# A change to a kernel

A Trainium2 kernel in raw Bass. Each change is traced through the code before it is run; then its result is given, and at the end why.

## The inputs

From the reference program:

~~~python
kernel_name = 'mk_prb_d2_jaxref_r8_6e8930'
~~~

The reference program's inputs, by name, type and shape:

~~~text
L0_attn_x: float32 [4, 512, 128]
L0_attn_wq: float32 [128, 128]
L0_attn_wk: float32 [128, 128]
L0_attn_wv: float32 [128, 128]
L0_attn_wa: float32 [128, 256]
L0_attn_wg: float32 [128, 128]
L0_attn_wo: float32 [128, 128]
L0_attn_rms_scale: float32 [128]
L0_ffn_wqkv: float32 [24, 128]
L0_ffn_w1: float32 [8, 704, 128]
L0_ffn_w2: float32 [8, 128, 352]
L1_attn_A_log: float32 [128, 16]
L1_attn_B_mat: float32 [128, 16]
L1_attn_C_mat: float32 [128, 16]
L1_attn_D_vec: float32 [128]
L1_attn_W_dt: float32 [128, 128]
L1_attn_b_dt: float32 [128]
L1_ffn_router_w: float32 [128, 64]
L1_ffn_router_b: float32 [64]
L1_ffn_w1: float32 [64, 128, 32]
L1_ffn_b1: float32 [64, 32]
L1_ffn_w2: float32 [64, 32, 128]
L1_ffn_b2: float32 [64, 128]
L1_ffn_sw1: float32 [2, 128, 256]
L1_ffn_sb1: float32 [2, 256]
L1_ffn_sw2: float32 [2, 256, 128]
L1_ffn_sb2: float32 [2, 128]
~~~

## The kernel

This version passes the check below. Parts that the changes do not touch are left out, as marked.

~~~python
import math
from contextlib import ExitStack
import concourse.bass as bass
from concourse import mybir
ALU = mybir.AluOpType
ACT = mybir.ActivationFunctionType
AX = mybir.AxisListType.X
F32 = mybir.dt.float32
F32R = mybir.dt.float32r
BF16 = mybir.dt.bfloat16
P = 128
TB = 512
# ... lines 13 to 16 left out
class Chain:
    def __init__(self, eng, sem, at=0):
        self.eng, self.sem, self.base, self.n = eng, sem, at, 0
    def __call__(self, ins):
        ins.then_inc(self.sem, 1)
        self.n += 1
        self.wait()
    def wait(self):
        self.eng.wait_ge(self.sem, self.base + self.n)
def program(nc, x, wq, wk, wv, wa, wg, wo, rms_scale, wqkv, w1, w2, A_log, B_mat, C_mat, D_vec, W_dt, b_dt,
            router_w, router_b, rw1, rb1, rw2, rb2, sw1, sb1, sw2, sb2, out):
    NB, T, D = x.shape
    NTOK = NB * T
    NT = NTOK // P
    TPB = TB // P
    E0, F2, _ = w1.shape
    F = F2 // 2
    FT = [(s, min(P, F - s)) for s in range(0, F, P)]
    NF = len(FT)
# ... lines 36 to 43 left out
    NTILE = NTOK * TOPK // P + E0 - 1
# ... lines 45 to 47 left out
    assert D == P and T == TB and NS == NG and E0 == 2 * NB and NF == 3
# ... lines 49 to 52 left out
    normed = nc.dram_tensor("normed", (NTOK, D), F32).ap()
    parts = nc.dram_tensor("parts", (NTOK * TOPK + NTILE * P, D), F32).ap()
    with ExitStack() as ctx:
# ... lines 56 to 61 left out
        ones = sb("ones", [P, TB])
# ... lines 63 to 78 left out
        def here():
            return (nc.sbuf_base + 31) // 32 * 32
        def over(base, limit):
            offset = base
            def place(name, shape, dt=F32):
                nonlocal offset
                t = nc.alloc_sbuf_tensor_at(name, shape, dt, offset=offset)
                offset += (math.prod(shape[1:]) * 4 + 31) // 32 * 32
                assert offset <= limit, (name, offset, limit)
                return t
            return place
        res = sb("res", [P, NT, P])
        base = here()
        xn_tok = sb("xn_tok", [P, NT, P])
        held = over(base, nc.sbuf_base)
# ... lines 94 to 100 stand in the diff
        xn_hi = sb("xn_hi", [P, NTOK], F32R)
        xn_lo = sb("xn_lo", [P, NTOK], F32R)
        in_tiles = over(base, nc.sbuf_base)
        xt_hi = [in_tiles(f"xt_hi_{r}", [P, P], F32R) for r in range(TRING)]
        xt_lo = [in_tiles(f"xt_lo_{r}", [P, P], F32R) for r in range(TRING)]
        t_sil = [in_tiles(f"t_sil_{r}", [P, F]) for r in range(2)]
        t_hid = [in_tiles(f"t_hid_{r}", [P, NF * P]) for r in range(TRING)]
        t_hid_t = [in_tiles(f"t_hid_t_{r}", [P, NF * P]) for r in range(2)]
        t_out = [in_tiles(f"t_out_{r}", [P, P]) for r in range(ORING)]
        slot_hot = over(base, nc.sbuf_base)("slot_hot", [P, NSEL, P])
        base = here()
        xr_hi = sb("xr_hi", [P, NTOK], F32R)
        xr_lo = sb("xr_lo", [P, NTOK], F32R)
        both = over(base, nc.sbuf_base)("both", [P, NT, TOPK, P])
        turning = over(base, nc.sbuf_base)
        turn_k = [turning(f"turn_k_{r}", [P, TB]) for r in range(2)]
        turn_th = [turning(f"turn_th_{r}", [P, TB]) for r in range(2)]
        turn_sin, turn_cos, turn_two = (turning(f"turn_{n}", [P, TB]) for n in ("sin", "cos", "two"))
        theta_mask = turning("theta_mask", [P, TB])
        stats = sb("stats", [P, NT, 6])
        mv = sb("mv", [P, NT, 2])
        nrm = sb("nrm", [P, 6, NT])
        qkv = sb("qkv", [P, NT, 3 * E0])
        base = here()
        pair = sb("pair", [P, NT, E0 * E0])
        held = over(base, nc.sbuf_base)
        kept += [held(f"kept_{n}", [P, TB]) for n in range(4, 6)]
        base = here()
        pair2 = sb("pair2", [P, NT, E0 * E0])
        held = over(base, nc.sbuf_base)
        kept += [held(f"kept_{n}", [P, TB]) for n in range(6, 8)]
        proj_raw = over(base, nc.sbuf_base)("proj_raw", [P, 6, P])
# ... lines 133 to 143 left out
        slot, slot_n, slot_p, slot_w = (sb(f"slot_{n}", [P, TOPK, NT]) for n in ("at", "n", "p", "w"))
        per_e = sb("per_e", [P, 5, E0])
        per_t = sb("per_t", [P, 4, NT])
        counts = sb("counts", [1, 2, NTILE])
        above = sb("above", [1, NTILE, E0])
        tile_e = sb("tile_e", [1, NTILE], mybir.dt.int32)
        base = here()
        at_all = sb("at_all", [P, 12, TB])
        at = {n: at_all[:, i, :] for i, n in enumerate((
# ... lines 153 to 163 stand in the diff
        sw1_lo = shared("sw1_lo", [P, ES, HS], F32R)
        sw2_sb = shared("sw2_sb", [P, NSH, P])
        sel = nc.alloc_sbuf_tensor_at("sel", [P, NG * P], BF16, offset=base + 4 * TB * 4)
        base = here()
        w_hi = sb("w_hi", [P, E0, F2], F32R)
        w_lo = sb("w_lo", [P, E0, F2], F32R)
        w_out = sb("w_out", [P, E0, NF, P])
        later = over(base, nc.sbuf_base)
        DECS = 3
        dec = [later(f"dec_{j}", [P, NTOK]) for j in range(DECS)]
        state = [later(f"state_{k}", [P, NTOK // 2]) for k in range(4)]
        hid = later("hid", [P, 2, NF, TB])
        sil = later("sil", [P, 2, TB])
        base = here()
        dt_t = sb("dt_t", [P, NTOK])
        win_t = sb("win_t", [P, NTOK])
        cw_b2 = sb("cw_b2", [E1, 2, TB])
        cw_hl = sb("cw_hl", [P, NTOK], F32R)
        first = over(base, nc.sbuf_base)
        rows = first("rows", [P, NT, D])
        proj_hi = first("proj_hi", [P, 6, P], F32R)
        proj_lo = first("proj_lo", [P, 6, P], F32R)
        wo_sb = first("wo_sb", [P, P])
        lower = first("lower", [P, P])
        upto = first("upto", [P, E0, NT])
        place = first("place", [P, E0, NT])
        later_base = base + 16 * 1024
# ... lines 191 to 196 stand in the diff
        u_t = xr_tok[:].rearrange("p a b -> p (a b)")
        y_t = xn_tok[:].rearrange("p a b -> p (a b)")
        sel_now = [sb(f"sel_now_{j}", [P, P], F32R) for j in range(2)]
        g_raw1 = [sb(f"g_raw1_{j}", [P, GE, H1]) for j in range(2)]
        g_hi = [sb(f"g_hi_{j}", [P, P], F32R) for j in range(2)]
        g_lo = [sb(f"g_lo_{j}", [P, P], F32R) for j in range(2)]
        g_w2 = [sb(f"g_w2_{j}", [P, P]) for j in range(2)]
        psum = ctx.enter_context(nc.psum_tensor("psum", [P, 8, TB], F32))
        ps = [psum[:, n, :] for n in range(8)]
        x_in = [sem(f"x_in{b}") for b in range(NB)]
# ... lines 207 to 210 left out
        dve_own, act_own, pool_own = sem("dve_own"), sem("act_own"), sem("pool_own")
        out_done = sem("out_done")
        consts_ready = sem("consts_ready")
        var_ready, root_ready, rms_ready = sem("var_ready"), sem("root_ready"), sem("rms_ready")
        tok_ready = sem("tok_ready")
        small_turned, small_hi, small_copied = sem("small_turned"), sem("small_hi"), sem("small_copied")
        weights_split = sem("weights_split")
        turned, hi_ready, lo_ready = sem("turned"), sem("hi_ready"), sem("lo_ready")
        qkv_t_made, qkv_t_copied = sem("qkv_t_made"), sem("qkv_t_copied")
        qkv_made, qkv_copied = sem("qkv_made"), sem("qkv_copied")
        r0_arg, r0_exp = sem("r0_arg"), sem("r0_exp")
        e_turned, e_copied, e_taken = sem("e_turned"), sem("e_copied"), sem("e_taken")
# ... lines 223 to 230 left out
        both_in = [sem(f"both_in{b}") for b in range(NB)]
        fr_pe, fr_act, fr_dve = sem("fr_pe"), sem("fr_act"), sem("fr_dve")
# ... lines 233 to 248 left out
        def blk(buf, b):
            return buf[:, b * TB:(b + 1) * TB]
        act_passed, pool_passed = sem("act_passed"), sem("pool_passed")
        NBLK = NB
        STEPS = 24
        BLOCKS = range(NB)
        def counted(steps, ops):
            table, total = {}, 0
            for name, b in steps:
# ... lines 258 to 272 stand in the diff
        FR_BESIDE = {-2: [("sign", 0), ("sign", 1)], -1: [("turn", 0)], 0: [("turn", 1)], 3: [("tan_a", 2)], 4: [("tan_b", 2)],
# ... lines 274 to 281 stand in the diff
        BACK_AT = (0, 9, 19, 28)
        BACK_STEPS = {"whole": 0, "rest": 1, "wrap": 2, "sin": 3, "double": 4, "spin": 5, "fall_i": 6, "fall_r": 7,
                      "sum": 8, "wo": 9, "add": 10}
        BACK_OPS = {"whole": 1, "rest": 1, "wrap": 3, "spin": 2, "fall_i": 2, "fall_r": 2, "sum": 3, "add": 1}
        def beside(n, names):
            return [(name, b) for b, first in enumerate(BACK_AT) for name in names if first + BACK_STEPS[name] == n]
        BK_DVE = counted([what for n in range(NTILE + 3) for what in beside(n, BACK_OPS)], BACK_OPS)
        BACK_ACT = {"sin": 3, "double": 2}
        BK_ACT = counted([what for n in range(NTILE + 3) for what in beside(n, BACK_ACT)], BACK_ACT)
# ... lines 291 to 297 left out
        HALF = NTOK // 2
        SCANS = 2 * GPI
        softplus_bufs = [[at[n] for n in names] for names in (
            ("s0", "s1", "q"), ("m2", "decay", "mag"), ("k", "kv", "ar"), ("ai", "neg", "sq"))]
# ... lines 302 to 304 left out
        def _(sp):
            def load_expert(e, j):
                for half in range(2):
                    r0 = half * F
                    sp.dma_start(e_raw1[j][:, half * NF:half * NF + 2, :],
                                 w1[e, r0:r0 + 2 * P, :].rearrange("... (c p) d -> ... p c d", p=P)
                                 ).then_inc(e_in[j], 16)
                    sp.dma_start(e_raw1[j][0:FT[2][1], half * NF + 2, :],
                                 w1[e, r0 + 2 * P:r0 + F, :]).then_inc(e_in[j], 16)
                sp.dma_start(e_raw2[j][:, :], w2[e, :, :]).then_inc(e_in[j], 16)
# ... lines 315 to 323 left out
            for b in range(NB):
# ... lines 325 to 342 left out
            for e in range(2, E0):
                sp.wait_ge(e_turned, 2 * (e - 2) + 2)
                load_expert(e, e % 2)
                if e == 3:
                    sp.wait_ge(tok_ready, NT)
                    sp.dma_start(normed.rearrange("(c p) d -> p c d", p=P), rows[:, :, :]).then_inc(normed_out, 16)
# ... lines 349 to 355 left out
            sp.wait_ge(fr_dve, max(FR_DVE.values()))
# ... lines 357 to 361 left out
            parts_v = parts[NTILE * P:NTILE * P + NTOK * TOPK, :].rearrange("(c p k) d -> p c (k d)", p=P, k=TOPK)
            for b in range(NB):
# ... lines 364 to 372 left out
            for b in range(NB):
# ... lines 374 to 376 left out
            sp.wait_ge(out_done, 16 * NB)
        @block.gpsimd
        def _(pool):
            own = Chain(pool, pool_own)
            own(pool.memset(ident[:, :], 0.0))
            own(pool.affine_select(out=ident[:, :], in_=ident[:, :], compare_op=ALU.not_equal, fill=1.0,
                                   base=0, pattern=[[-1, P]], channel_multiplier=1))
# ... lines 384 to 387 left out
            own(pool.memset(w_out[:, :, NF - 1, :], 0.0))
            pool.nop().then_inc(consts_ready, 1)
            own(pool.memset(lower[:, :], 1.0))
            own(pool.affine_select(out=lower[:, :], in_=lower[:, :], compare_op=ALU.is_gt, fill=0.0,
                                   base=0, pattern=[[1, P]], channel_multiplier=-1))
            own(pool.iota(numbers[:, 0:NTILE], [[P, NTILE]], base=0, channel_multiplier=1))
            own(pool.tensor_copy(spare[:, :], numbers[:, 0:NTILE]))
            own(pool.iota(numbers[:, :], [[1, P]], base=0, channel_multiplier=0))
            own(pool.tensor_copy(lane[:, :], numbers[:, :]))
            for k in range(TOPK):
                own(pool.iota(numbers[:, 0:NT], [[P * TOPK, NT]], base=NTILE * P + k, channel_multiplier=TOPK))
                own(pool.tensor_copy(part_no[:, k, :], numbers[:, 0:NT]))
            pool.nop().then_inc(consts_ready, 1)
            def split(src, hi, lo):
                own(pool.tensor_scalar(hi, src, 1.0, 0.0, ALU.mult, ALU.add))
                own(pool.tensor_tensor(lo, src, hi.bitcast(F32), ALU.subtract))
            pool.wait_ge(proj_in, 16 * 6)
# ... lines 405 to 410 stand in the diff
            pool.nop().then_inc(pads_ready, 1)
            def fetch(n):
                if n >= XRING:
                    pool.wait_ge(x_turned, n - XRING + 1)
                pool.indirect_dma_start(
                    out=x_tile[n % XRING][:, :], out_offset=None, in_=normed,
                    in_offset=bass.IndirectOffsetOnAxis(ap=token[:, n:n + 1], axis=0)).then_inc(x_tile_in[n % XRING], 16)
            pool.wait_ge(normed_out, 16)
# ... lines 419 to 426 left out
            def prepare(n):
# ... lines 428 to 432 left out
                if n == 29:
                    split(sw1_raw[:, :, :], sw1_hi[:, :, :], sw1_lo[:, :, :])
                    pool.nop().then_inc(weights_split, 1)
                if n == 31:
                    own(pool.memset(sel[:, :], 0.0))
                if n in (33, 35):
                    own(pool.affine_select(out=sel_v, in_=sel_v, compare_op=ALU.not_equal, fill=1.0,
                                           base=-E1 * ((n - 33) // 2), pattern=[[-1, E1], [0, H1]],
# ... lines 441 to 454 left out
            for j in range(DECS):
                own(pool.memset(dec[j][:, :].rearrange("p (b t) -> p b t", t=TB)[:, :, 0:1], 0.0))
# ... lines 457 to 490 left out
        def _(act):
            act.wait_ge(var_ready, 1)
            act.activation(nrm[:, 1, :], nrm[:, 0, :], ACT.Sqrt).then_inc(root_ready, 1)
            own = Chain(act, act_own)
            act.wait_ge(small_turned, 1)
            own(act.activation(vec_t[:, :], ps[7][:, 0:N_VEC], ACT.Copy))
            own(act.activation(turn_hi[:, 0, 0:3 * E0], ps[7][:, P:P + 3 * E0], ACT.Copy))
            own(act.activation(turn_hi[:, 1, :], ps[7][:, 2 * P:3 * P], ACT.Copy))
            act.nop().then_inc(small_hi, 1)
            act.wait_ge(var_ready, 2)
            act.activation(nrm[:, 4, :], nrm[:, 3, :], ACT.Sqrt).then_inc(root_ready, 1)
            for b in range(NBLK):
                act.wait_ge(turned, b + 1)
                act.activation(blk(xn_hi, b), ps[b][:, :], ACT.Copy).then_inc(hi_ready, 1)
            def copy_expert(e):
                act.wait_ge(e_turned, 2 * e + 1)
                act.activation(w_hi[:, e, :].rearrange("p (n f) -> p n f", f=F), psum[:, 6:8, 0:F], ACT.Copy
                               ).then_inc(e_copied, 1)
                act.wait_ge(e_turned, 2 * e + 2)
                own(act.activation(w_out[:, e, 0:2, :], ps[5][:, 0:2 * P].rearrange("p (c d) -> p c d", d=P),
                                   ACT.Copy))
                own(act.activation(w_out[0:FT[2][1], e, 2, :], ps[5][0:FT[2][1], 2 * P:3 * P], ACT.Copy))
                act.nop().then_inc(e_copied, 1)
# ... lines 514 to 562 stand in the diff
                step(act.activation(t2[b], ps[FR_BANK["g", b]][:, :], ACT.Silu))
                if b == 0:
                    leave_key(2)
                    leave_key(3)
            for b in LATE:
                step(act.activation(t3[b], held["ar"][b], ACT.Abs))
            def angle(b):
                step = Chain(act, fr_act, FR_ACT["angle", b] - 2)
                act.wait_ge(fr_dve, FR_DVE["tan_b", b])
                step(act.activation(held["decay"][b], held["decay"][b], ACT.Sigmoid))
                step(act.activation(t1[b], t1[b], ACT.Arctan))
            def attention(name, b):
                step = Chain(act, back_act, BK_ACT[name, b] - BACK_ACT[name])
                th, k = turn_th[b % 2][:, :], turn_k[b % 2][:, :]
                if name == "sin":
                    act.wait_ge(back_dve, BK_DVE["wrap", b])
                    step(act.activation(turn_cos[:, :], th, ACT.Abs))
                    step(act.activation(turn_sin[:, :], th, ACT.Sin, scale=math.pi))
                    step(act.activation(k, turn_cos[:, :], ACT.Sin, scale=-math.pi, bias=half_pi[:, 0:1]))
                else:
                    step(act.activation(th, turn_sin[:, :], ACT.Square))
                    step(act.activation(turn_cos[:, :], th, ACT.Copy, scale=-2.0, bias=1.0))
            def copy_x(n):
# ... lines 586 to 588 left out
                act.activation(xt_hi[n % TRING][:, :], ps[X_BANK][:, 0:P], ACT.Copy).then_inc(x_hi_ready, 1)
            def tile_silu(n):
# ... lines 591 to 593 left out
                act.activation(t_sil[n % 2][:, :], ps[H0_BANKS[n % 2][0]][:, 0:F], ACT.Silu).then_inc(sil_ready, 1)
            def copy_hidden(n):
# ... lines 596 to 598 left out
                act.activation(t_hid_t[n % 2][:, :], ps[H_BANK][:, 0:NF * P], ACT.Copy).then_inc(h_copied, 1)
            act.wait_ge(table_ready, 1)
            def weigh_out(n):
# ... lines 602 to 604 left out
                act.activation(t_out[n % ORING][:, :], ps[O_BANK][:, 0:P], ACT.Copy,
                               scale=weight[:, n:n + 1]).then_inc(o_out, 1)
# ... lines 607 to 623 left out
            own(act.activation(ssm_a[:, :], ssm_raw[:, 0, :], ACT.Exp))
            own(act.activation(ssm_a[:, :], ssm_a[:, :], ACT.Copy, scale=-1.0))
            act.activation(warm[:, 0:1], half_pi[:, :], ACT.Sqrt)
            act.wait_ge(var_ready, 3)
            act.activation(nrm[:, 1, :], nrm[:, 0, :], ACT.Sqrt).then_inc(root_ready, 1)
            act.activation(warm[:, 1:2], half_pi[:, :], ACT.Exp)
            for b in range(NBLK):
                act.wait_ge(turned, 2 * NBLK + b + 1)
                own(act.activation(blk(u_t, b), ps[b][:, :], ACT.Copy))
                act.activation(blk(xn_hi, b), blk(u_t, b), ACT.Copy).then_inc(hi_ready, 1)
            for b in range(NBLK):
                act.wait_ge(dt_made, b + 1)
                own(act.activation(blk(dt_t, b), ps[4 + b][:, :], ACT.Identity, bias=vec_t[:, V_BDT:V_BDT + 1]))
                act.nop().then_inc(dt_left, 1)
            def copy_cw(b):
                act.wait_ge(cw_turned, b + 1)
                act.activation(blk(cw_hl, b), ps[b % 2][:, :], ACT.Copy)
                if b >= 2:
                    act.wait_ge(b2_used, b - 1)
                act.activation(cw_b2[:, b % 2, :], ps[b % 2][0:E1, :], ACT.Copy).then_inc(cw_copied, 1)
            def decay(n):
                if n >= DECS:
                    act.wait_ge(scanned, 2 * (n - DECS) + 2)
                act.activation(dec[n % DECS][:, :].rearrange("p (b t) -> p b t", t=TB)[:, :, 1:TB],
                               dt_t[:, :].rearrange("p (b t) -> p b t", t=TB)[:, :, 1:TB], ACT.Exp,
                               scale=ssm_a[:, n:n + 1]).then_inc(decay_ready, 1)
            for c in range(NSH * NBLK):
                k, tb = divmod(c, NBLK)
                if c in range(NBLK):
                    own(act.activation(softplus_bufs[c][0][:, :], blk(dt_t, c), ACT.Abs))
                if c == AHEAD_OF_CW:
                    act.wait_ge(r1_arg, 1)
                    act.activation(pair[:, :, :], pair[:, :, :], ACT.Exp).then_inc(r1_exp, 1)
                    for b in range(NBLK):
                        e = softplus_bufs[b][0]
                        own(act.activation(e[:, :], e[:, :], ACT.Exp, scale=-1.0))
# ... lines 660 to 671 left out
            def silu(c):
# ... lines 673 to 677 left out
            for i in range(NG // GPI):
                for c in range(i * GSTEPS, (i + 1) * GSTEPS):
                    silu(c)
                    if c == 1:
                        act.wait_ge(win_ready, NBLK)
                        for n in range(GPI):
                            decay(n)
                if i < NG // GPI - 1:
                    for j in range(GPI):
                        decay((i + 1) * GPI + j)
        @block.vector
        def _(dve):
            own = Chain(dve, dve_own)
            def norm_stats(layer, done=0):
# ... lines 692 to 701 left out
                own(dve.tensor_scalar(nrm[:, 0, :], mv[:, :, 1], LN_EPS, None, ALU.add))
# ... lines 703 to 705 left out
            own(dve.reciprocal(nrm[:, 2, :], nrm[:, 1, :]))
            own(dve.tensor_tensor(nrm[:, 3, :], mv[:, :, 1], nrm[:, 2, :], ALU.mult))
            own(dve.tensor_tensor(nrm[:, 3, :], nrm[:, 3, :], nrm[:, 2, :], ALU.mult))
            own(dve.tensor_scalar(nrm[:, 3, :], nrm[:, 3, :], RMS_EPS, None, ALU.add))
            dve.nop().then_inc(var_ready, 1)
            for t in range(NT):
                dve.tensor_scalar(rows[:, t, :], res[:, t, :], mv[:, t, 0:1], nrm[:, 2, t:t + 1],
                                  ALU.subtract, ALU.mult).then_inc(tok_ready, 1)
# ... lines 714 to 721 left out
            for b in range(NBLK):
                dve.wait_ge(hi_ready, b + 1)
                dve.tensor_tensor(blk(xn_lo, b), ps[b][:, :], blk(xn_hi, b).bitcast(F32), ALU.subtract
                                  ).then_inc(lo_ready, 1)
# ... lines 726 to 732 left out
            pr = pair[:, :, :].rearrange("p t (e j) -> p t e j", j=E0)
# ... lines 734 to 739 left out
            dve.nop().then_inc(r0_arg, 1)
            dve.wait_ge(root_ready, 2)
            own(dve.reciprocal(nrm[:, 5, :], nrm[:, 4, :]))
            dve.nop().then_inc(rms_ready, 1)
            dve.wait_ge(r0_exp, 1)
# ... lines 745 to 755 left out
            dve.nop().then_inc(r0_arg, 1)
# ... lines 757 to 763 left out
            dve.wait_ge(r0_exp, 2)
# ... lines 765 to 768 left out
            for b in range(NBLK):
                dve.wait_ge(hi_ready, NBLK + b + 1)
                dve.scalar_tensor_tensor(blk(xr_lo, b), ps[1 + b][:, :], vec_t[:, V_RMS:V_RMS + 1],
                                         blk(xr_hi, b).bitcast(F32), ALU.mult, ALU.subtract).then_inc(lo_ready, 1)
# ... lines 773 to 824 left out
            step = Chain(dve, fr_dve)
            half = [slice(0, TB // 2), slice(TB // 2, TB)]
            def key_value(b):
                dve.wait_ge(fr_pe, FR_PE["v", b])
                dve.wait_ge(fr_act, FR_ACT["k", b])
                step(dve.tensor_tensor(held["kv"][b], ps[FR_BANK["v", b]][:, :], held["kv"][b], ALU.mult))
            def square(b):
                dve.wait_ge(fr_act, FR_ACT["ai", b])
                step(dve.tensor_tensor(t1[b], t1[b], held["decay"][b], ALU.add))
                step(dve.tensor_scalar(t1[b], t1[b], 2.0 ** -110, 2.0 ** 117, ALU.max, ALU.min))
            def turn_part(name, b):
                step = Chain(dve, fr_dve, FR_DVE[name, b] - FR_OPS[name])
                den = t3[b] if b in LATE else held["q"][b]
                if name == "tan_a":
                    dve.wait_ge(fr_act, max(FR_ACT["sqrt", b], FR_ACT["abs", b]))
                    step(dve.tensor_tensor(den, den, held["decay"][b], ALU.add))
                    step(dve.reciprocal(t1[b][:, half[0]], den[:, half[0]]))
                if name == "tan_b":
                    step(dve.reciprocal(t1[b][:, half[1]], den[:, half[1]]))
                    step(dve.tensor_tensor(t1[b], held["ai"][b], t1[b], ALU.mult))
                if name == "sign":
                    step(dve.tensor_scalar(t2[b], held["ar"][b], 0.0, -2.0, ALU.is_lt, ALU.mult))
                    step(dve.tensor_scalar(t3[b], t2[b], 1.0, 1.0 / math.pi, ALU.add, ALU.mult))
                if name == "turn":
                    dve.wait_ge(fr_act, FR_ACT["angle", b])
                    step(dve.tensor_tensor(t1[b], t1[b], t3[b], ALU.mult))
# ... lines 851 to 858 stand in the diff
            turn_part("tan_b", 0)
            dve.wait_ge(table_made, 1)
            slot_part, slot_weight = (ps[1][:, n * NTILE:(n + 1) * NTILE] for n in range(2))
            own(dve.tensor_tensor(part[:, :], slot_part, spare[:, :], ALU.max))
            own(dve.tensor_scalar(token_f[:, :], slot_part, -float(NTILE * P), 0.0, ALU.add, ALU.max))
            own(dve.tensor_scalar(token_f[:, :], token_f[:, :], 0.5, -0.25, ALU.mult, ALU.add))
# ... lines 865 to 870 stand in the diff
            key_value(2)
            key_value(3)
            for b in BLOCKS:
                dve.wait_ge(fr_pe, FR_PE["q", b])
                dve.wait_ge(fr_act, FR_ACT["silu", b])
                step(dve.tensor_tensor(held["q"][b], ps[FR_BANK["q", b]][:, :], t2[b], ALU.mult))
            def attention(name, b):
                step = Chain(dve, back_dve, BK_DVE[name, b] - BACK_OPS[name])
                th, k = turn_th[b % 2][:, :], turn_k[b % 2][:, :]
                kv, q, ar, ai, decay = (held[n][b] for n in ("kv", "q", "ar", "ai", "decay"))
                sin, cos, two = turn_sin[:, :], turn_cos[:, :], turn_two[:, :]
                if name == "whole":
                    step(dve.tensor_tensor_scan(k, ones[:, :], ar, 0.0, ALU.mult, ALU.add))
                if name == "rest":
                    step(dve.tensor_tensor_scan(th, ones[:, :], ai, 0.0, ALU.mult, ALU.add))
                if name == "wrap":
                    step(dve.tensor_scalar(ar, k, ROUND_INT, ROUND_INT, ALU.add, ALU.subtract))
                    step(dve.tensor_tensor(k, k, ar, ALU.subtract))
                    step(dve.tensor_tensor(th, k, th, ALU.add))
                if name == "spin":
                    dve.wait_ge(back_act, BK_ACT["double", b])
                    step(dve.scalar_tensor_tensor(two, sin, 2.0, k, ALU.mult, ALU.mult))
                    step(dve.tensor_tensor(k, kv, cos, ALU.mult))
                if name == "fall_i":
                    step(dve.tensor_tensor(sin, kv, two, ALU.mult))
                    step(dve.tensor_tensor_scan(ai, decay, sin, 0.0, ALU.mult, ALU.add))
                if name == "fall_r":
                    step(dve.tensor_tensor_scan(ar, decay, k, 0.0, ALU.mult, ALU.add))
                    step(dve.tensor_tensor(ar, ar, cos, ALU.mult))
                if name == "sum":
                    step(dve.tensor_tensor(ai, ai, two, ALU.mult))
                    step(dve.tensor_tensor(ar, ar, ai, ALU.add))
                    step(dve.tensor_tensor(kv, ar, q, ALU.mult))
# ... lines 904 to 911 left out
            def gate(n):
# ... lines 913 to 915 left out
                dve.tensor_tensor(t_hid[n % TRING][:, 0:F], t_sil[n % 2][:, :], ps[H0_BANKS[n % 2][1]][:, 0:F],
# ... lines 917 to 943 left out
            own(dve.reciprocal(nrm[:, 2, :], nrm[:, 1, :]))
            for t in range(NT):
                dve.tensor_scalar(xn_tok[:, t, :], res[:, t, :], mv[:, t, 0:1], nrm[:, 2, t:t + 1],
                                  ALU.subtract, ALU.mult).then_inc(tok_ready, 1)
            for b in range(NBLK):
                dve.wait_ge(hi_ready, 2 * NBLK + b + 1)
                dve.tensor_tensor(blk(xn_lo, b), blk(u_t, b), blk(xn_hi, b).bitcast(F32), ALU.subtract
                                  ).then_inc(lo_ready, 1)
# ... lines 952 to 970 left out
            own(dve.tensor_tensor(pair[:, :, :], logits, top[:, :, 0:1].to_broadcast([P, NT, E1]), ALU.subtract))
            dve.nop().then_inc(r1_arg, 1)
            dve.wait_ge(r1_exp, 1)
            own(dve.tensor_tensor(pair[:, :, :], pair[:, :, :], pair2[:, :, :], ALU.mult))
            own(dve.tensor_reduce(rrow[:, 0, :], pair[:, :, :], AX, ALU.add))
            own(dve.reciprocal(rrow[:, 1, :], rrow[:, 0, :]))
            dve.wait_ge(turned, 3 * NBLK)
            for n in range(2):
                own(dve.tensor_tensor(xn_tok[:, :, n * E1:(n + 1) * E1], pair[:, :, :],
                                      rrow[:, 1, :, None].to_broadcast([P, NT, E1]), ALU.mult))
            dve.nop().then_inc(cw_ready, 1)
            def split_cw(b):
                dve.wait_ge(cw_copied, b + 1)
                low = cw_hl[E1:P, b * TB:(b + 1) * TB]
                own(dve.tensor_tensor(low, ps[b % 2][E1:P, :], low.bitcast(F32), ALU.subtract))
                dve.nop().then_inc(cw_split, 1)
            def softplus(b):
# ... lines 988 to 994 left out
                own(dve.scalar_tensor_tensor(blk(dt_t, b), blk(dt_t, b), 0.0, l[:, :], ALU.max, ALU.add))
                own(dve.tensor_tensor(blk(win_t, b), blk(dt_t, b), blk(u_t, b), ALU.mult))
# ... lines 997 to 1037 left out
            for b in range(NBLK):
                own(dve.scalar_tensor_tensor(blk(y_t, b), ps[4 + b][:, :], sb2_sum[:, 0:1], blk(y_t, b),
# ... lines 1040 to 1046 left out
        def _(pe):
            pe.wait_ge(consts_ready, 1)
            pe.wait_ge(turn_in, 16 * 8)
            pe.transpose(ps[7][:, 0:N_VEC], vec_raw[:, :], ident[0:N_VEC, 0:N_VEC])
            pe.transpose(ps[7][:, P:P + 3 * E0], turn_raw[0:3 * E0, 0, :], ident[0:3 * E0, 0:3 * E0])
            pe.transpose(ps[7][:, 2 * P:3 * P], turn_raw[:, 1, :], ident[:, :]).then_inc(small_turned, 1)
            def turn_tiles(src, bank, first):
                for t in range(NT):
                    pe.wait_ge(tok_ready, first + t + 1)
                    ins = pe.transpose(ps[bank + t // TPB][:, (t % TPB) * P:(t % TPB + 1) * P], src[:, t, 0:D], ident[:, :])
# ... lines 1057 to 1063 stand in the diff
                    pe.wait_ge(e_copied, 3 * e)
                for half in range(2):
                    for n, (f0, m) in enumerate(FT):
                        ins = pe.matmul(ps[6 + half][:, f0:f0 + m], e_raw1[j][0:m, half * NF + n, :],
                                        ident[0:m, 0:m], start=n == 0, stop=n == NF - 1, skip_group_check=True)
                ins.then_inc(e_turned, 1)
# ... lines 1070 to 1082 stand in the diff
                product(pe, ps[b][0:3 * E0, :], turn_hi[:, 0, 0:3 * E0], turn_lo[:, 0, 0:3 * E0],
                        blk(xn_hi, b), blk(xn_lo, b)).then_inc(qkv_t_made, 1)
            for t in range(NT):
                pe.wait_ge(qkv_t_copied, t // TPB + 1)
# ... lines 1087 to 1103 stand in the diff
                if bank in held_by:
                    other = held_by[bank]
                    if other[0] == "v":
                        pe.wait_ge(fr_dve, FR_DVE["kv", other[1]])
                    elif other[0] == "q":
                        pe.wait_ge(fr_dve, FR_DVE["q", other[1]])
                    elif other[0] == "g":
# ... lines 1111 to 1122 stand in the diff
                    ins = pe.matmul(ps[ATT_BANK][:, n * P:(n + 1) * P], held["kv"][b][:, n * P:(n + 1) * P],
                                    wo_sb[:, :], start=True, stop=True)
                ins.then_inc(back_pe, 1)
            def expert_of(n):
                return bass.ds(pe.value_load(tile_e[0:1, n:n + 1], min_val=0, max_val=E0 - 1), 1)
            def turn_x(n):
                pe.wait_ge(x_tile_in[n % XRING], 16 * (n // XRING + 1))
                if n >= 1:
                    pe.wait_ge(x_lo_ready, n)
                pe.transpose(ps[X_BANK][:, 0:P], x_tile[n % XRING][:, 0:D], ident[:, :]).then_inc(x_turned, 1)
            def hidden(n):
# ... lines 1134 to 1137 left out
                half = [slice(0, F), slice(F, F2)]
                acc = [ps[b][:, 0:F] for b in H0_BANKS[n % 2]]
# ... lines 1140 to 1149 left out
            def turn_hidden(n):
# ... lines 1151 to 1153 left out
                for c in range(NF):
                    ins = pe.transpose(ps[H_BANK][:, c * P:(c + 1) * P], t_hid[n % TRING][:, c * P:(c + 1) * P],
                                       ident[:, :])
                ins.then_inc(h_turned, 1)
            def output(n):
                e = expert_of(n)
                pe.wait_ge(h_copied, n + 1)
                if n >= 1:
                    pe.wait_ge(o_out, n)
                for c in range(NF):
                    ins = pe.matmul(ps[O_BANK][:, 0:P], t_hid_t[n % 2][:, c * P:(c + 1) * P],
# ... lines 1165 to 1182 stand in the diff
            pe.wait_ge(fr_act, FR_ACT["silu", NB - 1])
            pe.wait_ge(pads_ready, 1)
            for n in range(-2, NTILE + 3):
                if n + 2 < NTILE:
                    turn_x(n + 2)
                if 0 <= n < NTILE:
                    hidden(n)
                if 0 <= n - 2 < NTILE:
                    turn_hidden(n - 2)
# ... lines 1192 to 1195 left out
            turn_tiles(xn_tok, 0, 2 * NT)
            pe.wait_ge(weights_split, 2)
            pe.wait_ge(late_in, 16 * 8)
            for b in range(NBLK):
                pe.wait_ge(hi_ready, 2 * NBLK + b + 1)
                pe.wait_ge(lo_ready, 2 * NBLK + b + 1)
                product(pe, ps[b][0:E1, :], rout_hi[:, :], rout_lo[:, :], blk(xn_hi, b), blk(xn_lo, b)
                        ).then_inc(lg_made, 1)
            for b in range(NBLK):
# ... lines 1205 to 1210 left out
                product(pe, ps[4 + b][:, :], turn_hi[:, 1, :], turn_lo[:, 1, :], blk(xn_hi, b), blk(xn_lo, b)
                        ).then_inc(dt_made, 1)
            def shared_in(c):
# ... lines 1214 to 1217 left out
                product(pe, ps[2 + c % 2][:, :], sw1_hi[:, e, n * P:(n + 1) * P], sw1_lo[:, e, n * P:(n + 1) * P],
                        blk(xn_hi, tb), blk(xn_lo, tb)).then_inc(sh_made, 1)
# ... lines 1220 to 1226 left out
            def turn_cw(b):
# ... lines 1228 to 1231 left out
                for n in range(TPB):
                    ins = pe.transpose(ps[b % 2][:, n * P:(n + 1) * P], xn_tok[:, b * TPB + n, :], ident[:, :])
# ... lines 1234 to 1254 left out
            def expert_in(c):
# ... lines 1256 to 1261 left out
                product(pe, ps[c % 2][:, :], g_hi[j][:, :], g_lo[j][:, :], blk(xn_hi, tb), blk(xn_lo, tb)
# ... lines 1263 to 1265 left out
                pe.matmul(ps[2 + c % 2][:, :], sel_now[j][:, :], blk(cw_hl, tb), start=True, stop=True
# ... lines 1267 to 1288 left out
            for b in range(NBLK):
                pe.wait_ge(sum_ready, b + 1)
                for n in range(TPB):
                    ins = pe.transpose(ps[b][:, n * P:(n + 1) * P], y_t[:, b * TB + n * P:b * TB + (n + 1) * P],
# ... lines 1293 to 1315 left out
~~~

## The check

Each version is built for the chip and then run in the instruction-level simulator with its race detector on. The run must end, and the outputs must be finite and agree with the reference within bounds. A version can fail by a data race, a semaphore race, a deadlock, NaN or inf, wrong values, a read of memory that it has not written, or a refusal by the build. The simulator fills memory that was never written with NaN and refuses most reads of bytes that still belong to an earlier tile.

## Change 1, to the kernel above

~~~diff
--- before.py
+++ after.py
@@ -94,7 +94,8 @@
         kept = [held(f"kept_{n}", [P, TB]) for n in range(4)]
         base = here()
         xr_tok = sb("xr_tok", [P, NT, P])
-        qkv_t = over(base, nc.sbuf_base)("qkv_t", [3 * E0, NTOK])
+        staged = over(base, nc.sbuf_base)
+        e_raw1 = [staged(f"e_raw1_{j}", [P, 2 * NF, P]) for j in range(2)]
         loaded = over(base, nc.sbuf_base)
         x_tile = [loaded(f"x_tile_{r}", [P, D]) for r in range(XRING)]
         base = here()
@@ -153,11 +154,10 @@
             "k", "kv", "ar", "ai", "sq", "m2", "mag", "decay", "neg", "q", "s0", "s1"))}
         kept = [a[:, :] for a in kept] + list(at.values())
         held = {n: kept[i * NB:(i + 1) * NB] for i, n in enumerate(("kv", "q", "ar", "ai", "decay"))}
-        staged = over(base, nc.sbuf_base)
-        e_raw1 = [staged(f"e_raw1_{j}", [P, 2 * NF, P]) for j in range(2)]
-        e_raw2 = [staged(f"e_raw2_{j}", [P, F]) for j in range(2)]
         base = here()
         for_front = sb("for_front", [P, 6, TB])
+        staged = over(base + 4 * TB * 4, nc.sbuf_base)
+        e_raw2 = [staged(f"e_raw2_{j}", [P, F]) for j in range(2)]
         shared = over(base, nc.sbuf_base)
         sw1_raw = shared("sw1_raw", [P, ES, HS])
         sw1_hi = shared("sw1_hi", [P, ES, HS], F32R)
@@ -191,6 +191,7 @@
         tile_hot = nc.alloc_sbuf_tensor_at("tile_hot", [P, NSEL, 2, NTILE], F32, offset=later_base)
         front_2 = nc.alloc_sbuf_tensor_at("front_2", [P, 6, TB], F32, offset=later_base)
         assert later_base + 6 * TB * 4 <= nc.sbuf_base
+        qkv_t = over(later_base, nc.sbuf_base)("qkv_t", [3 * E0, NTOK])
         t1 = [for_front[:, b, :] for b in range(NB)]
         t2 = [for_front[:, NB + b, :] for b in range(2)] + [front_2[:, NB + b, :] for b in range(2)]
         t3 = [front_2[:, b, :] for b in range(NB)]
@@ -258,15 +259,16 @@
                 total += ops[name]
                 table[name, b] = total
             return table
-        PROJ = ([("ar", 0, 2), ("ai", 0, 3), ("ar", 1, 4), ("ai", 1, 5), ("ar", 2, 2), ("ai", 2, 3), ("ar", 3, 4),
-                 ("ai", 3, 5), ("k", 0, 6), ("v", 0, 7), ("k", 1, 2), ("v", 1, 3), ("g", 0, 4), ("q", 0, 5)],
+        PROJ = ([("ar", 0, 1), ("ai", 0, 2), ("ar", 1, 3), ("ai", 1, 4), ("ar", 2, 1), ("ai", 2, 2), ("ar", 3, 3),
+                 ("ai", 3, 4), ("k", 0, 6), ("v", 0, 7), ("k", 1, 2), ("v", 1, 3), ("g", 0, 4), ("q", 0, 5)],
                 [("k", 2, 6), ("v", 2, 7), ("k", 3, 2), ("v", 3, 3), ("g", 1, 4), ("q", 1, 0), ("g", 2, 4), ("q", 2, 1),
                  ("g", 3, 4), ("q", 3, 5)])
         FR_BANK = {(name, b): bank for part_ in PROJ for name, b, bank in part_}
         FR_PE = counted([(name, b) for part_ in PROJ for name, b, _ in part_], {n: 1 for n in ("k", "v", "ar", "ai", "g", "q")})
         LATE = (2, 3)
-        FR_ACT = counted([(name, b) for b in BLOCKS for name in ("ar", "ai")] + [("k", 0), ("k", 1), ("abs", 0), ("abs", 1)]
-                         + [("sqrt", b) for b in BLOCKS] + [("silu", 0), ("k", 2), ("k", 3)]
+        FR_ACT = counted([(name, b) for b in (0, 1, 2) for name in ("ar", "ai")]
+                         + [("abs", 0), ("abs", 1), ("sqrt", 0), ("sqrt", 1), ("ar", 3), ("ai", 3), ("sqrt", 2), ("sqrt", 3)]
+                         + [("k", 0), ("k", 1), ("silu", 0), ("k", 2), ("k", 3)]
                          + [("silu", b) for b in (1, 2, 3)]
                          + [("abs", 2), ("abs", 3)] + [("angle", b) for b in BLOCKS],
                          {"ar": 2, "ai": 2, "k": 1, "abs": 1, "sqrt": 1, "silu": 1, "angle": 2})
@@ -274,8 +276,8 @@
                      9: [("sign", 2)], 12: [("tan_a", 3)], 13: [("tan_b", 3)], 18: [("turn", 2)], 22: [("sign", 3)],
                      23: [("turn", 3)]}
         ANGLES_AT = 14
-        FR_DVE = counted([("kv", 0), ("kv", 1)] + [("m2", b) for b in BLOCKS]
-                         + [(name, b) for b in (0, 1) for name in ("tan_a", "tan_b")] + [("kv", 2), ("kv", 3)]
+        FR_DVE = counted([("m2", b) for b in BLOCKS] + [(name, 0) for name in ("tan_a", "tan_b")] + [("kv", 0), ("kv", 1)]
+                         + [(name, 1) for name in ("tan_a", "tan_b")] + [("kv", 2), ("kv", 3)]
                          + [("q", b) for b in BLOCKS] + [what for n in sorted(FR_BESIDE) for what in FR_BESIDE[n]],
                          {"kv": 1, "m2": 2, "tan_a": 2, "tan_b": 2, "q": 1, "sign": 2, "turn": 4})
         FR_OPS = {"sign": 2, "turn": 4, "tan_a": 2, "tan_b": 2}
@@ -405,6 +407,11 @@
             pool.wait_ge(lo_ready, NBLK)
             split(proj_raw[:, :, :], proj_hi[:, :, :], proj_lo[:, :, :])
             pool.nop().then_inc(weights_split, 1)
+            pool.wait_ge(rms_ready, 1)
+            pool.wait_ge(tok_ready, NT)
+            for t in range(NT):
+                pool.tensor_scalar(xn_tok[:, t, :], rows[:, t, :], nrm[:, 5, t:t + 1], 0.0, ALU.mult, ALU.add
+                                   ).then_inc(tok_ready, 1)
             pool.wait_ge(table_made, 1)
             for r in range(TRING):
                 own(pool.memset(t_hid[r][:, F:NF * P], 0.0))
@@ -514,49 +521,49 @@
                 act.wait_ge(e_taken, e + 1)
                 act.activation(w_lo[:, e, :].rearrange("p (n f) -> p n f", f=F), psum[:, 6:8, 0:F], ACT.Copy
                                ).then_inc(e_copied, 1)
+            for b in range(NBLK):
+                act.wait_ge(qkv_t_made, b + 1)
+                act.activation(blk(qkv_t, b), ps[b][0:3 * E0, :], ACT.Copy).then_inc(qkv_t_copied, 1)
             act.wait_ge(consts_ready, 2)
             copy_expert(0)
-            for b in range(NBLK):
-                act.wait_ge(qkv_t_made, b + 1)
-                act.activation(blk(qkv_t, b), ps[b][0:3 * E0, :], ACT.Copy).then_inc(qkv_t_copied, 1)
+            act.wait_ge(r0_arg, 1)
+            act.activation(pair[:, :, :], pair[:, :, :], ACT.Exp).then_inc(r0_exp, 1)
             copy_expert(1)
             copy_expert(2)
-            act.wait_ge(r0_arg, 1)
-            act.activation(pair[:, :, :], pair[:, :, :], ACT.Exp).then_inc(r0_exp, 1)
-            copy_expert(3)
-            act.wait_ge(rms_ready, 1)
-            act.wait_ge(tok_ready, NT)
-            for t in range(NT):
-                act.activation(xn_tok[:, t, :], rows[:, t, :], ACT.Copy, scale=nrm[:, 5, t:t + 1]
-                               ).then_inc(tok_ready, 1)
             act.wait_ge(r0_arg, 2)
             act.activation(rsm[:, 1, :, :], rsm[:, 1, :, :], ACT.Exp).then_inc(r0_exp, 1)
-            copy_expert(4)
             for b in range(NBLK):
                 act.wait_ge(turned, NBLK + b + 1)
                 act.activation(blk(xr_hi, b), ps[1 + b][:, :], ACT.Identity,
                                scale=vec_t[:, V_RMS:V_RMS + 1]).then_inc(hi_ready, 1)
-            for e in range(5, E0):
-                copy_expert(e)
-            act.wait_ge(e_copied, 3 * E0)
+            copy_expert(3)
             step = Chain(act, fr_act)
-            for b in BLOCKS:
+            def leave_decay(b):
                 act.wait_ge(fr_pe, FR_PE["ar", b])
                 step(act.activation(held["ar"][b], ps[FR_BANK["ar", b]][:, :], ACT.Copy))
                 step(act.activation(held["decay"][b], held["ar"][b], ACT.Square))
                 act.wait_ge(fr_pe, FR_PE["ai", b])
                 step(act.activation(held["ai"][b], ps[FR_BANK["ai", b]][:, :], ACT.Copy))
                 step(act.activation(t1[b], held["ai"][b], ACT.Square))
+            def size(b):
+                act.wait_ge(fr_dve, FR_DVE["m2", b])
+                step(act.activation(held["decay"][b], t1[b], ACT.Sqrt))
             def leave_key(b):
                 act.wait_ge(fr_pe, FR_PE["k", b])
                 step(act.activation(held["kv"][b], ps[FR_BANK["k", b]][:, :], ACT.Copy))
+            for b in (0, 1, 2):
+                copy_expert(4 + b)
+                leave_decay(b)
+            copy_expert(7)
+            for b in (0, 1):
+                step(act.activation(held["q"][b], held["ar"][b], ACT.Abs))
+            size(0)
+            size(1)
+            leave_decay(3)
+            size(2)
+            size(3)
             leave_key(0)
             leave_key(1)
-            for b in (0, 1):
-                step(act.activation(held["q"][b], held["ar"][b], ACT.Abs))
-            for b in BLOCKS:
-                act.wait_ge(fr_dve, FR_DVE["m2", b])
-                step(act.activation(held["decay"][b], t1[b], ACT.Sqrt))
             act.wait_ge(table_made, 1)
             for b in BLOCKS:
                 act.wait_ge(fr_pe, FR_PE["g", b])
@@ -851,8 +858,6 @@
                     step(dve.scalar_tensor_tensor(t1[b], t2[b], -0.25, t1[b], ALU.mult, ALU.add))
                     step(dve.tensor_scalar(held["ar"][b], t1[b], ROUND_TURN, ROUND_TURN, ALU.add, ALU.subtract))
                     step(dve.tensor_tensor(held["ai"][b], t1[b], held["ar"][b], ALU.subtract))
-            key_value(0)
-            key_value(1)
             for b in BLOCKS:
                 square(b)
             turn_part("tan_a", 0)
@@ -865,6 +870,9 @@
             own(dve.tensor_scalar(token[:, :], token_f[:, :], ROUND_INT, ROUND_INT, ALU.add, ALU.subtract))
             own(dve.tensor_copy(weight[:, :], slot_weight))
             dve.nop().then_inc(table_ready, 1)
+            step = Chain(dve, fr_dve, FR_DVE["tan_b", 0])
+            key_value(0)
+            key_value(1)
             turn_part("tan_a", 1)
             turn_part("tan_b", 1)
             step = Chain(dve, fr_dve, FR_DVE["tan_b", 1])
@@ -1057,7 +1065,7 @@
                     if t % TPB == TPB - 1:
                         ins.then_inc(turned, 1)
             turn_tiles(rows, 0, 0)
-            def turn_expert(e):
+            def turn_expert(e, between=()):
                 j = e % 2
                 pe.wait_ge(e_in[j], 80 * (e // 2 + 1))
                 if e > 0:
@@ -1070,13 +1078,14 @@
                 for n, (f0, m) in enumerate(FT):
                     ins = pe.transpose(ps[5][0:m, n * P:(n + 1) * P], e_raw2[j][:, f0:f0 + m], ident[:, :])
                 ins.then_inc(e_turned, 1)
+                for name, b, bank in between:
+                    project(name, b, bank)
                 pe.wait_ge(e_copied, 3 * e + 1)
                 for half in range(2):
                     ins = pe.matmul(ps[6 + half][:, 0:F], minus[:, :], w_hi[:, e, half * F:(half + 1) * F], start=False,
                                     stop=True, skip_group_check=True)
                 ins.then_inc(e_taken, 1)
             pe.wait_ge(small_copied, 1)
-            turn_expert(0)
             for b in range(NBLK):
                 pe.wait_ge(hi_ready, b + 1)
                 pe.wait_ge(lo_ready, b + 1)
@@ -1087,17 +1096,14 @@
                 ins = pe.transpose(ps[0][:, t * 3 * E0:(t + 1) * 3 * E0], qkv_t[:, t * P:(t + 1) * P],
                                    ident[0:3 * E0, 0:3 * E0])
             ins.then_inc(qkv_made, 1)
-            for e in range(1, 5):
+            for e in range(3):
                 turn_expert(e)
             turn_tiles(xn_tok, 1, NT)
-            turn_expert(5)
             pe.wait_ge(chosen_ready, 1)
             pe.wait_ge(consts_ready, 3)
             chosen = rsm[:, 3, :, :].rearrange("p t e -> p (t e)")
             pe.matmul(ps[0][:, 0:P], lower[:, :], chosen, start=True, stop=True)
             pe.matmul(ps[0][:, P:2 * P], ones[:, 0:P], chosen, start=True, stop=True).then_inc(ranked, 1)
-            turn_expert(6)
-            turn_expert(7)
             COLUMN = {"k": 0, "v": 1, "ar": 2, "ai": 3, "g": 4, "q": 5}
             held_by = {}
             def project(name, b, bank):
@@ -1111,12 +1117,18 @@
                         pe.wait_ge(fr_act, FR_ACT["silu", other[1]])
                     else:
                         pe.wait_ge(fr_act, FR_ACT[other])
-                elif bank == 1:
+                if (name, bank) == ("q", 1):
                     pe.wait_ge(table_ready, 1)
                 held_by[bank] = (name, b)
                 n = COLUMN[name]
                 product(pe, ps[bank][:, :], proj_hi[:, n, :], proj_lo[:, n, :], blk(xr_hi, b), blk(xr_lo, b)
                         ).then_inc(fr_pe, 1)
+            turn_expert(3)
+            pe.wait_ge(weights_split, 1)
+            pe.wait_ge(hi_ready, 2 * NBLK)
+            pe.wait_ge(lo_ready, 2 * NBLK)
+            for b in BLOCKS:
+                turn_expert(4 + b, PROJ[0][2 * b:2 * b + 2])
             def attention(b):
                 pe.wait_ge(back_dve, BK_DVE["sum", b])
                 for n in range(TPB):
@@ -1165,18 +1177,14 @@
                                     w_out[:, e, c, :].rearrange("p a d -> p (a d)"),
                                     start=(c == 0), stop=(c == NF - 1))
                 ins.then_inc(o_made, 1)
-            pe.wait_ge(e_copied, 3 * E0)
-            pe.wait_ge(weights_split, 1)
-            pe.wait_ge(hi_ready, 2 * NBLK)
-            pe.wait_ge(lo_ready, 2 * NBLK)
-            for name, b, bank in PROJ[0]:
-                project(name, b, bank)
             pe.wait_ge(hot_ready, 1)
+            pe.wait_ge(fr_act, FR_ACT["ar", 2])
             for c in range(NSEL):
                 ins = pe.matmul(ps[1][:, 0:2 * NTILE], slot_hot[:, c, :], tile_hot[:, c, :, :].rearrange("p a n -> p (a n)"),
                                 start=c == 0, stop=c == NSEL - 1)
             ins.then_inc(table_made, 1)
-            for name, b, bank in PROJ[1]:
+            pe.wait_ge(e_copied, 3 * E0)
+            for name, b, bank in PROJ[0][2 * NB:] + PROJ[1]:
                 project(name, b, bank)
             pe.wait_ge(tile_e_ready, 1)
             pe.wait_ge(fr_dve, FR_DVE["q", NB - 1])
~~~

### Trace

**Step 1. Hunks in order.**
- SBUF: `e_raw1` moves onto `xr_tok`, where `x_tile` also lies. `e_raw2` moves to `for_front` + 4*TB*4. `qkv_t` moves to `later_base`, under `tile_hot` and `front_2`.
- Tables: `PROJ` uses banks 1-4 for ar/ai. `FR_ACT` and `FR_DVE` are reordered.
- Pool: takes the `xn_tok` scaling from ACT, with waits on `rms_ready` and `tok_ready`.
- ACT: qkv_t copies come before expert 0. `leave_decay(b)` sits between expert copies. `size` precedes `leave_key`. The wait `e_copied >= 3*E0` is dropped.
- DVE: `key_value(0)` and `(1)` move behind the table, with a new Chain.
- PE: expert turns are re-placed, and projections go inside `turn_expert(4..7)`. The bank 1 guard becomes `("q", 1)`. The table matmul waits for `FR_ACT["ar", 2]`.

**Step 2. Sizes.** The asserts and `ps[4 + b]` fit NB=4, T=512: NTOK=2048, NT=16, E0=8. `e_raw1` takes 2 x 3072 = 6144 B inside the 8192 B of `xr_tok`. `e_raw2` has F between 257 and 384, so at most 2 x 1536 = 3072 B at offset 8192 of the 12288 B `for_front`. In the `first` group: rows 8192, proj_hi and proj_lo 6144, then wo_sb, lower, upto and place at 512 each, which is exactly 16384, so `later_base` starts past them. `qkv_t` takes 8192 B, below the 12288 B that the assert covers. All fit, and each `over` limit holds.

**Step 3. Can `x_tile` overwrite `e_raw1` before expert 7 is read?** The gather needs `token`, which DVE writes after `dve.wait_ge(table_made, 1)`. The fetch's own wait is in lines left out. PE issues the table matmul after all of `turn_expert(7)`, and the Trainium skill's TensorE page says matmuls start and complete in program order. `table_made` therefore covers the reads of both `e_raw` buffers.

**Step 4. `e_raw2` against `for_front`.** `leave_decay` writes `t1[0..3]`, bytes 0 to 8191, the first three while experts are still loading; `e_raw2` starts at 8192. `t2[0]` and `t2[1]` do share its bytes. Their first writer is the ACT Silu behind `act.wait_ge(table_made, 1)`. The DVE "sign" writes come after the q products, later still. No overlap in time.

**Step 5. `at_all`.** `held["ar"]`, `["ai"]` and `["decay"]` are the twelve `at` slots. `leave_decay(0)` writes them with experts 5-7 unread, which was unsafe while `e_raw1` and `e_raw2` lived there. Both have left, so dropping the wait on 24 exposes nothing on SBUF. For PSUM banks 5-7, PE holds `pe.wait_ge(e_copied, 3 * E0)` before k0 (bank 6), v0 (7) and q0 (5).

**Step 6. `qkv_t` against `tile_hot`.** ACT writes `qkv_t` after `qkv_t_made`; PE reads it after `qkv_t_copied`, then raises `qkv_made`. `tile_hot` holds routing results that follow from those values. Its writer is left out, but its data depend on `qkv_made`. `t3` and `t2[2..3]` in `front_2` come after `table_made`.

**Step 7. The Pool scaling.** The operands are SBUF, the scalar is [P,1], and the op is mult then add 0.0, so the value is the same as before. `nrm[:, 5]` is guarded by `rms_ready`, `rows` by `tok_ready >= 16`. Pool's increments make 17..32 and start only after 16, so the PE waits NT+t+1 can be met by nothing else. Does Pool reach this code? It needs `lo_ready >= 4` and `proj_in`. `lo_ready` comes from the first turn. The place where `proj_in` is loaded is left out. Were it behind the load of expert 5 or later, PE would block in `turn_tiles(xn_tok, 1, NT)` after expert 2. The printed lines do not show that. `proj_raw` lies on `pair2`, which fits a load ahead of routing.

**Step 8. ACT and PE cycle, early part.** PE: qkv products, transposes, experts 0-2. ACT: four qkv_t copies, expert 0, `r0_arg` 1, experts 1 and 2, `r0_arg` 2, four xr_hi copies, expert 3. Expert 1 on PE waits `e_copied` 3, from copy 0. `r0_arg` 1 needs `qkv_made`, which precedes all expert turns. The xr_hi copies need `turned` 5..8, issued after PE expert 2, whose last wait is `e_copied` 7, already behind ACT. `minus` is used after `e_copied` 1, which ACT gives past `consts_ready` 2. No cycle.

**Step 9. Experts 4-7.** PE expert 4: `e_copied` 12, `e_turned` 9 and 10, ar0 into bank 1, ai0 into bank 2, `e_copied` 13, `e_taken` 5. ACT copies expert 4, waits `e_taken` 5, gives 15, then `leave_decay(0)`: fr_act 1..4. Expert 6: ar2 on bank 1 waits fr_act 2, ai2 on bank 2 waits 4, both ahead of ACT's copy 6. Expert 7: ar3 on bank 3 waits 6, ai3 on bank 4 waits 8, from `leave_decay(1)`. Banks 1-4 held the xr transposes, whose readers end by `hi_ready` 8 and `lo_ready` 8, both waited for before expert 4.

**Step 10. Counts.** FR_ACT: ai2=12, abs 13 and 14, sqrt0=15, sqrt1=16, ar3=18, ai3=20, sqrt2=21, sqrt3=22, k0=23, k1=24, silu0=25, k2=26, k3=27, silu1-3=28-30. The code issues exactly that order. FR_DVE: m2 = 2,4,6,8; tan_a0=10, tan_b0=12, kv0=13, kv1=14, tan_a1=16, tan_b1=18, kv2=19. The new Chain starts at 12, and `key_value` reads the rebound `step`. The FR_PE order matches: eight projections in the experts, then `PROJ[0][8:] + PROJ[1]`.

**Step 11. DVE and ACT.** `size(0)` waits m2=2, given from fr_act 4. `square(3)` waits 20, which ACT reaches after sizes 0 and 1 (m2 values 2 and 4). `tan_a` 0 waits 15. PE's v2 on bank 7 waits kv0=13, which follows `table_made`, already issued. No cycle.

**Step 12. Bank 1.** The table matmul waits fr_act 10, after ACT's copy of ar2 at step 9. q2 is the only ("q", 1), and it waits fr_act 10 plus `table_ready`, so DVE has finished reading the slots. k1 waits 12, v1 waits 18, g0 waits 20. The guards cover every reuse.

**Step 13. Abs into `held["q"][0..1]`, over `pair`.** Does it come too early for DVE's routing? It follows `e_taken` 8, which follows PE's waits on `chosen_ready` and `lo_ready` 8. The earlier order reached DVE through those same two waits. DVE lines 773-824 are left out.

**Step 14. Weighing.** The riskiest new access is `leave_decay` and the gathers beside moved expert staging; the new addresses and the PE order of `table_made` close it. The unseen place of `proj_in` is the remaining risk. No printed line yields a fault, so the forecast is a pass.

Verdict before the run: it passes the check (chance of passing: 83 in 100).

### Result

The version passed the check.

## Why change 1 passed

A near version failed with a data race:

~~~text
RaceCondition: Single-core race (core 0)
WRITE(tile_hot_121) without proper synchronization with prior op READ(e_raw1_0_123) which is PE instruction #110, but this WRITE is only synchronized with PE instructions through #98.
Prior Instruction I-3576 :  PE Matmult wait:S[e_copied]>=12 out=[dt.float32@psum_set+3072:[[4096, 128], [1, 128]]] in=[dt.float32@ident_set:[[128, 128], [1, 128]], dt.float32@e_raw1_0_123_set:[[768, 128], [1, 128]]] start_tensor_calc=True stop_tensor_calc=False tile_size=(128, 128) tile_position=(0, 0) 
[cut]
~~~

From that version to this one:

~~~diff
--- before.py
+++ after.py
@@ -95,5 +95,6 @@
         base = here()
         xr_tok = sb("xr_tok", [P, NT, P])
-        qkv_t = over(base, nc.sbuf_base)("qkv_t", [3 * E0, NTOK])
+        staged = over(base, nc.sbuf_base)
+        e_raw1 = [staged(f"e_raw1_{j}", [P, 2 * NF, P]) for j in range(2)]
         loaded = over(base, nc.sbuf_base)
         x_tile = [loaded(f"x_tile_{r}", [P, D]) for r in range(XRING)]
@@ -191,6 +192,5 @@
         front_2 = nc.alloc_sbuf_tensor_at("front_2", [P, 6, TB], F32, offset=later_base)
         assert later_base + 6 * TB * 4 <= nc.sbuf_base
-        staged = over(later_base + 3 * TB * 4, nc.sbuf_base)
-        e_raw1 = [staged(f"e_raw1_{j}", [P, 2 * NF, P]) for j in range(2)]
+        qkv_t = over(later_base, nc.sbuf_base)("qkv_t", [3 * E0, NTOK])
         t1 = [for_front[:, b, :] for b in range(NB)]
         t2 = [for_front[:, NB + b, :] for b in range(2)] + [front_2[:, NB + b, :] for b in range(2)]
~~~

The weak point is where expert staging goes once experts 3 to 7 are turned after routing.
- In the near version `e_raw1` started at `later_base + 3 * TB * 4`, 6144 B past the start of `tile_hot`. The message shows the `tile_hot` write ordered only through PE #98.
- PE #110 waits `e_copied` >= 12, writes psum+3072 (bank 6) and reads `e_raw1_0`, so it is the first matmul of `turn_expert(4)`. `turn_expert(3)` issues 6 + 3 + 2 = 11 PE instructions, 99 to 109, so #98 is likely the matmul that raises `ranked`. Routing may build the table from there, while experts 3 to 7 still read their staging.
- This version has `e_raw1` in `staged = over(base, nc.sbuf_base)` under `xr_tok`. The next tenant there is `x_tile`, filled by a gather whose `token` DVE makes after `table_made`; PE issues that matmul after `turn_expert(7)`.
- `qkv_t` goes under `tile_hot` instead. Its last reads end at `qkv_made`, and routing starts from that.

The rule, from the message: a write over bytes of another buffer that another engine reads needs a wait that covers the last read of those bytes.

On a chip. No chip run of this version is shown, and a pass in the simulator leaves that open.

The trace in hindsight. The forecast was right. Step 3, on `e_raw1` and `x_tile`, and step 6, on `qkv_t` and `tile_hot`, decided it together. Neither asked what would happen with `e_raw1` itself under `tile_hot`, the near version's fault.

Recounted: 16384 B before `later_base`, FR_ACT 30 at the last silu, FR_DVE 19 at kv2, `e_copied` 12, 13 and 15 at expert 4.

Left-out lines carried part of step 3 (the gather's own wait), step 6 (the writer of `tile_hot`), step 7 (the place of the `proj_in` load) and step 13 (DVE's reads of `pair`). The pass settles these for the checker: no hang from `proj_in`, and no race on those bytes.

To carry over. When work is moved later past a signal such as `ranked`, list each buffer that it still reads and the next writer of those bytes, and check that the writer's wait covers the last moved read rather than an earlier instruction of the same engine.
